# A change to a kernel

A Trainium2 kernel in raw Bass for eight cores. Each change is traced through the code before it is run; then its result is given, and at the end why.

## The inputs

From the reference program:

~~~python
kernel_name = 'mk_seq_preln_d1_jaxref_1024_ae75c6'
def setup_inputs(seed: int = 0):
    np.random.seed(seed)
    _w = jnp.asarray
    def _L0_attn_setup():
        import jax, jax.numpy as jnp
        import numpy as np
        N_HEADS = 16
        SCALE = 8.0
        key = jax.random.key(seed)
        k1, k2, k3, k4 = jax.random.split(key, 4)
        b, n, d_model, inner = (8, 2048, 1024, 1024)
        x = jax.random.normal(k1, (b, n, d_model), dtype=jnp.float32)
        Wqkv = jax.random.normal(k2, (3 * inner, d_model), dtype=jnp.float32) * (1.0 / np.sqrt(d_model))
        Wproj = jax.random.normal(k3, (d_model, inner), dtype=jnp.float32) * (1.0 / np.sqrt(inner))
        bproj = jax.random.normal(k4, (d_model,), dtype=jnp.float32) * 0.01
        return {'x': x, 'Wqkv': Wqkv, 'Wproj': Wproj, 'bproj': bproj}
    _L0_attn_in = _L0_attn_setup()
    def _L0_ffn_setup():
        import jax, jax.numpy as jnp
        import numpy as np
        HIDDEN = 1024
        INNER = 4096
        def _weight_quant(w):
            scale = 1.0 / jnp.clip(jnp.mean(jnp.abs(w)), 1e-05)
            wq = jnp.clip(jnp.round(w * scale), -1.0, 1.0) / scale
            return w + jax.lax.stop_gradient(wq - w)
        def _act_quant(x):
            scale = 127.0 / jnp.clip(jnp.max(jnp.abs(x), axis=-1, keepdims=True), 1e-05)
            xq = jnp.clip(jnp.round(x * scale), -128.0, 127.0) / scale
            return x + jax.lax.stop_gradient(xq - x)
        def _bitlinear(x, w):
            return jnp.einsum('bsi,oi->bso', _act_quant(x), _weight_quant(w))
        key = jax.random.key(seed)
        k0, k1, k2, k3 = jax.random.split(key, 4)
        x = jax.random.normal(k0, (4, 2048, HIDDEN), dtype=jnp.float32)
        w_gate = jax.random.normal(k1, (INNER, HIDDEN), dtype=jnp.float32) / np.sqrt(HIDDEN)
        w_up = jax.random.normal(k2, (INNER, HIDDEN), dtype=jnp.float32) / np.sqrt(HIDDEN)
        w_down = jax.random.normal(k3, (HIDDEN, INNER), dtype=jnp.float32) / np.sqrt(INNER)
        return {'x': x, 'w_gate': w_gate, 'w_up': w_up, 'w_down': w_down}
    _L0_ffn_in = _L0_ffn_setup()
    _d = {
        "L0_attn_x": _L0_attn_in["x"],
        "L0_attn_Wqkv": _L0_attn_in["Wqkv"],
        "L0_attn_Wproj": _L0_attn_in["Wproj"],
        "L0_attn_bproj": _L0_attn_in["bproj"],
        "L0_ffn_w_gate": _L0_ffn_in["w_gate"],
        "L0_ffn_w_up": _L0_ffn_in["w_up"],
        "L0_ffn_w_down": _L0_ffn_in["w_down"],
    }
    _x0 = _d["L0_attn_x"]
    _d["L0_attn_x"] = jax.random.normal(jax.random.fold_in(jax.random.key(seed), 1), (32, 2048, 1024), dtype=_x0.dtype)
    del _x0
    return _d
~~~

## The kernel

This version passes the check below. Parts that the changes do not touch are left out, as marked.

~~~python
import numpy as np
import ml_dtypes
import concourse.bass as bass
import concourse.mybir as mybir
from concourse.bass_utils import run_bass_kernel_spmd
# ... lines 6 to 11 stand in the diff
MAGIC = float(np.float32(1.5 * 2.0 ** 23))
NEG = -30080.0
EPS = 1e-5
D = 1024
FI = 4096
TOK = 512
NSUB = 4
NGRP = TOK // 8
# ... lines 20 to 34 left out
def build_nc(nt):
    n_tok = nt * TOK
    nc = bass.Bass("TRN2", target_bir_lowering=False)
    x_h = nc.dram_tensor("x", [n_tok, D], F32, kind="ExternalInput").ap()
    wqkvT_h = nc.dram_tensor("wqkvT", [D, 3 * D], F32, kind="ExternalInput").ap()
    wprojT_h = nc.dram_tensor("wprojT", [D, D], F32, kind="ExternalInput").ap()
    bproj_h = nc.dram_tensor("bproj", [1, D], F32, kind="ExternalInput").ap()
    wgT_h = nc.dram_tensor("wgT", [D, FI], F32, kind="ExternalInput").ap()
    wuT_h = nc.dram_tensor("wuT", [D, FI], F32, kind="ExternalInput").ap()
# ... lines 44 to 53 stand in the diff
    mask_h = nc.inline_tensor(mask_np, name="c_mask_h").ap()
    onesr_h = nc.inline_tensor(ones_row_np, name="c_onesr_h").ap()
    onesc_h = nc.inline_tensor(ones_col_np, name="c_onesc_h").ap()
# ... lines 57 to 69 stand in the diff
    with ExitStack() as ctx:
        e = ctx.enter_context
        c_id = e(nc.sbuf_tensor("c_id", [128, 128], BF16))
        c_sw = e(nc.sbuf_tensor("c_sw", [128, 128], BF16))
        c_1r = e(nc.sbuf_tensor("c_1r", [1, 128], BF16))
        c_1c = e(nc.sbuf_tensor("c_1c", [128, 1], F32))
        c_1rf = e(nc.sbuf_tensor("c_1rf", [1, 128], F32))
        wsc = e(nc.sbuf_tensor("wsc", [128, 4], F32))
# ... lines 78 to 90 stand in the diff
            "t_qkv", "c_qkvev", "t_ksw", "v_ksw",
# ... lines 92 to 116 stand in the diff
        atsb0 = e(nc.sbuf_tensor("atsb0", [128, 512], BF16))
        v8sb0 = e(nc.sbuf_tensor("v8sb0", [128, 256], BF16))
        AB = (nc.sbuf_base + 31) // 32 * 32
        KB = 1024
        def at(name, shape, dtype, off):
# ... lines 122 to 128 stand in the diff
        x_sb = [at(f"x_sb{i}", [128, 4096], F32, 64 * KB + 16 * KB * i) for i in range(2)]
        xn_tm = at("xn_tm", [128, 4096], BF16, 96 * KB)
        xn_fm = at("xn_fm", [128, 4096], BF16, 104 * KB)
        attn_fm = at("attn_fm", [128, 4096], BF16, 112 * KB)
        qt = at("qt", [128, 4096], BF16, 120 * KB)
# ... lines 134 to 149 left out
        v8sb3 = at("v8sb3", [128, 256], BF16, 196 * KB)
        s1f = [s1f0, s1f1]
        esb = [esb0, esb1]
        asb = [asb0, asb1, asb2, asb3]
        atsb = [atsb0, atsb1, atsb2, atsb3]
# ... lines 155 to 176 stand in the diff
            sync.dma_start(out=c_sw[:], in_=swap_h).then_inc(SM["s_wa"], 16)
            sync.dma_start(out=c_mask[:], in_=mask_h).then_inc(SM["s_wa"], 16)
            sync.dma_start(out=c_1r[:], in_=onesr_h).then_inc(SM["s_wa"], 16)
            sync.dma_start(out=c_1c[:], in_=onesc_h).then_inc(SM["s_wa"], 16)
            sync.dma_start(out=c_1rf[:], in_=onesrf_h).then_inc(SM["s_wa"], 16)
# ... lines 182 to 190 left out
            for j in range(NPC):
# ... lines 192 to 197 left out
                sync.dma_start(out=dstv, in_=psrc).then_inc(SM["s_st2a" if j % 2 == 0 else "s_st2b"], 16)
            for i in range(nt):
                if i >= 2:
                    sync.wait_ge(SM["v_pe"], 8 * (i - 1))
                src = x_h[i * TOK:(i + 1) * TOK, :].rearrange("(s p) d -> p s d", p=128)
                dst = x_sb[i % 2][:].rearrange("p (s d) -> p s d", s=NSUB)
# ... lines 204 to 241 stand in the diff
                        in_=wprojT_h.rearrange("(m p) f -> p m f", p=128)).then_inc(SM["s_wag"], 16)
            g.dma_start(out=bproj[:], in_=bproj_h).then_inc(SM["s_wag"], 16)
# ... lines 244 to 251 stand in the diff
                g.wait_ge(SM["v_pe"], 8 * (i + 1))
# ... lines 253 to 271 stand in the diff
            t.wait_ge(SM["s_wag"], 16 * 3)
            t.matmul(P[0][0:1, 0:NPC], c_1c[:], acc_sb[:], start=True, stop=True).then_inc(SM["t_sums"], 1)
            t.wait_ge(SM["v_scales"], 1)
            t.matmul(P[1][:, 0:3], c_1rf[0:1, :], sums_sb[0:1, 8:11], start=True, stop=True).then_inc(SM["g_bc"], 1)
            for i in range(nt):
                t.wait_ge(SM["c_xn"], i + 1)
                for b in range(8):
# ... lines 279 to 290 left out
                    for kk in range(4):
                        mc = q * 4 + kk
                        ins = t.matmul(P[[2, 3, 0, 1][b % 4]][:, kk * 128:(kk + 1) * 128],
# ... lines 294 to 299 left out
                for c in range(24):
                    if i * 24 + c >= 2:
                        t.wait_ge(SM["c_qkvev"], i * 24 + c - 1)
                    for m in range(8):
                        ins = t.matmul(P[2 + c % 2][:],
# ... lines 305 to 314 left out
                def t_at(bb):
                    ib = i * NBAT + bb
                    BA = P[6] if (bb % 2 == 0 or bb == NBAT - 1) else P[0]
# ... lines 318 to 367 left out
                for bb in range(NBAT):
                    ib = i * NBAT + bb
                    Sb = P[4 + bb % 2]
                    BV = P[7] if (bb % 2 == 0 or bb == NBAT - 1) else P[1]
# ... lines 372 to 376 left out
                    for g4 in range(4):
                        G = bb * 4 + g4
# ... lines 379 to 398 left out
                    for g4 in range(4):
                        G = bb * 4 + g4
# ... lines 401 to 403 left out
                        ins = t.matmul(BV[64:128, g4 * 64:(g4 + 1) * 64], vt[64:128, qs],
# ... lines 405 to 422 left out
                t_at(NBAT - 1)
                t_av(NBAT - 2)
# ... lines 425 to 506 stand in the diff
                sc.activation(lns[:, 24:28], lns[:, 20:24], AF.Sqrt).then_inc(SM["c_sq"], 1)
            c_sqrt(0)
            for i in range(nt):
                for b in range(8):
                    s2, q = b // 2, b % 2
                    sc.wait_ge(SM["t_xnT"], i * 8 + b + 1)
                    dst = xn_fm[:].rearrange("p (mc t) -> p mc t", mc=8)[
                        :, q * 4:(q + 1) * 4, s2 * 128:(s2 + 1) * 128]
                    srcv = P[[2, 3, 0, 1][b % 4]][:].rearrange("p (mc4 t) -> p mc4 t", mc4=4)
                    sc.copy(dst, srcv).then_inc(SM["c_xnfm"], 1)
                for c in range(24):
                    sc.wait_ge(SM["t_qkv"], i * 24 + c + 1)
                    src = P[2 + c % 2][:].rearrange("p (G tb) -> p G tb", G=NGRP)
                    if c < 8:
                        dst = qt[:].rearrange("p (G c3 tb) -> p G c3 tb", G=NGRP, c3=8)[:, :, c, :]
                        ins = sc.mul(dst, src, 0.125)
                    elif c < 16:
                        dst = kt[:].rearrange("p (G c3 tb) -> p G c3 tb", G=NGRP, c3=8)[:, :, c - 8, :]
                        ins = sc.copy(dst, src)
                    else:
                        dst = vt[:].rearrange("p (G c3 tb) -> p G c3 tb", G=NGRP, c3=8)[:, :, c - 16, :]
                        ins = sc.copy(dst, src)
# ... lines 529 to 531 left out
                def sc_atev(bb):
                    ib = i * NBAT + bb
                    BA = P[6] if (bb % 2 == 0 or bb == NBAT - 1) else P[0]
# ... lines 535 to 538 left out
                def sc_avev(bb):
                    ib = i * NBAT + bb
                    BV = P[7] if (bb % 2 == 0 or bb == NBAT - 1) else P[1]
                    sc.wait_ge(SM["t_AV"], ib + 1)
                    srcv = BV[:, 256:512].rearrange("p (g4 c8 tb) -> p g4 c8 tb", g4=4, c8=8)
                    dst = attn_fm[:].rearrange("p (c8 t) -> p c8 t", c8=8)[
                        :, :, bb * 32:(bb + 1) * 32].rearrange("p c8 (g4 tb) -> p g4 c8 tb", g4=4)
                    sc.copy(dst, srcv).then_inc(SM["c_AVev"], 1)
                for bb in range(NBAT):
                    ib = i * NBAT + bb
                    BV = P[7] if (bb % 2 == 0 or bb == NBAT - 1) else P[1]
# ... lines 550 to 554 left out
                    for g4 in range(4):
                        ins = sc.activation(esb[bb % 2][:, g4 * 128:(g4 + 1) * 128],
# ... lines 557 to 559 left out
                    ins.then_inc(SM["c_E"], 1)
                    sc.wait_ge(SM["t_V8"], ib + 1)
                    if ib >= 4:
                        sc.wait_ge(SM["t_AV"], ib - 3)
                    sc.copy(v8sb[bb % 4][:], BV[:, 0:256]).then_inc(SM["c_V8ev"], 1)
# ... lines 565 to 568 left out
                sc_atev(NBAT - 2)
                sc_avev(NBAT - 3)
# ... lines 571 to 617 stand in the diff
            STT = v.scalar_tensor_tensor
            v.wait_ge(SM["t_sums"], 1)
            v.tensor_copy(sums_sb[0:1, 0:NPC], P[0][0:1, 0:NPC])
# ... lines 621 to 625 left out
            TS(sums_sb[0:1, 51:53], sums_sb[0:1, 48:50], 1.0 / (D * FI), 1e-5, ALU.mult, ALU.max)
            TS(sums_sb[0:1, 53:54], sums_sb[0:1, 50:51], 1.0 / (FI * D), 1e-5, ALU.mult, ALU.max)
            v.drain()
            v.reciprocal(sums_sb[0:1, 8:11], sums_sb[0:1, 51:54]).then_inc(SM["v_scales"], 1)
# ... lines 630 to 635 stand in the diff
                if j >= 2:
                    v.wait_ge(SM[f"s_qo{j % 2}"], 16 * (j // 2))
                TS(qtmp[:, 0:w], stage[j % 2][:, 0:w], wsc[:, sw_col(j):sw_col(j) + 1],
                   MAGIC, ALU.mult, ALU.add).then_inc(SM["v_stg"], 1)
# ... lines 640 to 646 stand in the diff
                ro = 36 if i % 2 == 0 else 44
                v.wait_ge(SM[f"s_x{i % 2}"], 16 * (i // 2 + 1))
                for s2 in range(NSUB):
                    xs = xb[:, s2 * 1024:(s2 + 1) * 1024]
# ... lines 651 to 677 left out
                for s2 in range(NSUB):
                    ins = TS(xn_tm[:, s2 * 1024:(s2 + 1) * 1024],
# ... lines 680 to 685 left out
            for i in range(nt):
# ... lines 687 to 692 left out
                def v_s1(bb):
# ... lines 694 to 701 left out
                    v.reduce_max(lns[:, mx], s1f[bb % 2][:].rearrange("p (g c) -> p g c", g=4),
                                 axis=AX.X, negate=True).then_inc(SM["v_S2"], 1)
# ... lines 704 to 716 left out
                def v_pevac(s, pc):
# ... lines 718 to 724 left out
                    STT(xnew_sb[i % 2][:, s * 1024 + pc * 512: s * 1024 + (pc + 1) * 512],
                        (P[4 + pc] if s == 3 else P[2 + j % 2])[:], 1.0,
                        xb[:, s * 1024 + pc * 512: s * 1024 + (pc + 1) * 512],
                        ALU.mult, ALU.add).then_inc(SM["v_pe"], 1)
# ... lines 729 to 739 left out
                v_pevac(2, 0)
# ... lines 741 to 862 stand in the diff
        block.scalar(scalar_body)
# ... lines 864 to 900 left out
    nt = per_core // TOK
# ... lines 902 to 912 left out
~~~

## The check

Each version is built for the chip and then run in the instruction-level simulator with its race detector on. The run must end, and the outputs must be finite and agree with the reference within bounds. A version can fail by a data race, a semaphore race, a deadlock, NaN or inf, wrong values, a read of memory that it has not written, or a refusal by the build. The simulator fills memory that was never written with NaN and refuses most reads of bytes that still belong to an earlier tile.

## Change 1, to the kernel above

~~~diff
--- before.py
+++ after.py
@@ -6,6 +6,7 @@
 from contextlib import ExitStack
 F32 = mybir.dt.float32
 BF16 = mybir.dt.bfloat16
+FP8 = mybir.dt.float8e4
 ALU = mybir.AluOpType
 AF = mybir.ActivationFunctionType
 AX = mybir.AxisListType
@@ -44,10 +45,10 @@
     wdT_h = nc.dram_tensor("wdT", [FI, D], F32, kind="ExternalInput").ap()
     out_h = nc.dram_tensor("out", [n_tok, D], F32, kind="ExternalOutput").ap()
     xnew_h = nc.dram_tensor("xnew_scr", [n_tok, D], F32).ap()
-    hq_h = nc.dram_tensor("hq_scr", [nt * NSUB, 128, FI], BF16).ap()
-    wgq_h = nc.dram_tensor("wgq_scr", [D, FI], BF16).ap()
-    wuq_h = nc.dram_tensor("wuq_scr", [D, FI], BF16).ap()
-    wdq_h = nc.dram_tensor("wdq_scr", [FI, D], BF16).ap()
+    wgq_h = nc.dram_tensor("wgq_scr", [8, 128, FI], FP8).ap()
+    wuq_h = nc.dram_tensor("wuq_scr", [8, 128, FI], FP8).ap()
+    wdq_h = nc.dram_tensor("wdq_scr", [128, 32 * D], FP8).ap()
+    ntot = nt * NSUB
     ident_np, swap_np, mask_np, ones_row_np, ones_col_np = _consts()
     ident_h = nc.inline_tensor(ident_np, name="c_ident_h").ap()
     swap_h = nc.inline_tensor(swap_np, name="c_swap_h").ap()
@@ -57,13 +58,13 @@
     onesrf_h = nc.inline_tensor(np.ones((1, 128), dtype=np.float32), name="c_onesrf_h").ap()
     def piece_desc(j):
         if j < 8:
-            return wgT_h[j * 128:(j + 1) * 128, :], wgq_h[j * 128:(j + 1) * 128, :], FI
+            return wgT_h[j * 128:(j + 1) * 128, :], wgq_h[:, :, j * 512:(j + 1) * 512].rearrange("c p f -> p c f"), FI
         if j < 16:
             k = j - 8
-            return wuT_h[k * 128:(k + 1) * 128, :], wuq_h[k * 128:(k + 1) * 128, :], FI
+            return wuT_h[k * 128:(k + 1) * 128, :], wuq_h[:, :, k * 512:(k + 1) * 512].rearrange("c p f -> p c f"), FI
         k = j - 16
         src = wdT_h[k * 512:(k + 1) * 512, :].rearrange("(s p) f -> p s f", p=128)
-        dst = wdq_h[k * 512:(k + 1) * 512, :].rearrange("(s p) f -> p s f", p=128)
+        dst = wdq_h[:, k * 4096:(k + 1) * 4096]
         return src, dst, FI
     def sw_col(j):
         return 0 if j < 8 else (1 if j < 16 else 2)
@@ -78,13 +79,16 @@
         sums_sb = e(nc.sbuf_tensor("sums_sb", [1, 64], F32))
         acc_sb = e(nc.sbuf_tensor("acc_sb", [128, NPC], F32))
         gam = e(nc.sbuf_tensor("gam", [128, 64], F32))
-        agm = e(nc.sbuf_tensor("agm", [128, 8], F32))
+        agm = e(nc.sbuf_tensor("agm", [128, 4], F32))
+        wm127 = e(nc.sbuf_tensor("wm127", [128, 4], F32))
+        c_nhalf = e(nc.sbuf_tensor("c_nhalf", [128, 1], F32))
         lns = e(nc.sbuf_tensor("lns", [128, 72], F32))
         ln2 = e(nc.sbuf_tensor("ln2", [128, 96], F32))
         P = [e(nc.psum_tensor(f"pb{i}", [128, 512], F32)) for i in range(8)]
         sem_names = [
-            "s_wa", "s_wag", "s_stg0", "s_stg1", "s_st2a", "s_st2b", "s_qo0", "s_qo1", "s_x0", "s_x1", "s_wb1", "s_wb2",
-            "s_xno0", "s_xno1", "s_xni0", "s_xni1", "s_xni2", "s_hqo0", "s_hqo1", "s_hqia", "s_hqib", "s_xnia", "s_xnib",
+            "s_wa", "s_wag", "s_stg0", "s_stg1", "s_st2a", "s_st2b", "s_qo0", "s_qo1", "s_x0", "s_x1",
+            "s_xno0", "s_xno1", *[f"s_wg{c}" for c in range(8)], *[f"s_wu{c}" for c in range(8)],
+            *[f"s_wd{c}" for c in range(4)], *[f"s_xb{c}" for c in range(5)],
             "s_out0", "s_out1", "g_bc",
             "c_abs", "t_sums", "v_scales", "v_stg", "v_q",
             "v_st1", "c_sq", "v_ln", "c_xn", "t_xnT", "c_xnfm",
@@ -92,25 +96,11 @@
             "t_S", "v_S2", "c_E", "v_A",
             "t_At", "c_Atev", "t_V8", "c_V8ev", "t_AV", "c_AVev",
             "t_pj", "v_pe",
-            "v_st2", "c_sq2", "v_xq", "t_xqT", "c_xqfm",
-            "t_g", "c_g", "t_u", "c_u", "v_M", "v_hq", "t_hqT", "c_hqfm",
+            "v_st2", "g_rs", "v_xq", "t_xqT", "a_xq",
+            "t_g", "a_silu", "t_u", "v_m", "v_hq", "t_hqT", "a_hq",
             "t_d", "v_o",
         ]
         SM = {n: e(nc.semaphore(n)) for n in sem_names}
-        DU = {}
-        def dmax(eng, out, in_, semname):
-            ins = eng.dma_start(out=out, in_=in_).then_inc(SM[semname], 16)
-            tot = 0
-            for u in ins.ins.sync.on_update:
-                if u.id == SM[semname].num:
-                    tot += u.update_value
-            if semname in DU:
-                assert DU[semname] == tot, (semname, DU[semname], tot)
-            else:
-                DU[semname] = tot
-            return ins
-        def du(semname):
-            return DU[semname]
         s1f0 = e(nc.sbuf_tensor("s1f0", [128, 512], F32))
         esb0 = e(nc.sbuf_tensor("esb0", [128, 512], F32))
         asb0 = e(nc.sbuf_tensor("asb0", [128, 512], BF16))
@@ -122,7 +112,7 @@
             assert AB + off + _bytes(shape, dtype) <= 229344, (name, off)
             return nc.alloc_sbuf_tensor_at(name, shape, dtype, offset=AB + off)
         def _bytes(shape, dtype):
-            esz = 4 if dtype == F32 else 2
+            esz = {F32: 4, BF16: 2, FP8: 1}[dtype]
             return shape[1] * esz
         wqkvT = at("wqkvT_sb", [128, 8 * 3072], BF16, 0)
         wprojT = at("wprojT_sb", [128, 8 * 1024], BF16, 48 * KB)
@@ -155,22 +145,21 @@
         v8sb = [v8sb0, v8sb1, v8sb2, v8sb3]
         stage = [at(f"stage{i}", [128, FI], F32, 120 * KB + 16 * KB * i) for i in range(2)]
         qtmp = at("qtmp", [128, FI], F32, 152 * KB)
-        qout = [at(f"qout{i}", [128, FI], BF16, 168 * KB + 8 * KB * i) for i in range(2)]
-        wgq = at("wgq_sb", [128, 8 * FI], BF16, 0)
-        wuq = at("wuq_sb", [128, 8 * FI], BF16, 64 * KB)
-        xnsub = [at(f"xnsub{i}", [128, 1024], F32, 128 * KB + 4 * KB * i) for i in range(2)]
-        xqm = at("xqm", [128, 1024], F32, 136 * KB)
-        xq_tm = [at(f"xq_tm{i}", [128, 1024], BF16, 140 * KB + 2 * KB * i) for i in range(3)]
-        xq_fm = [at(f"xq_fm{i}", [128, 1024], BF16, 146 * KB + 2 * KB * i) for i in range(2)]
-        silug = [at(f"silug{i}", [128, 512], F32, 150 * KB + 2 * KB * i) for i in range(2)]
-        u_sb = [at(f"u_sb{i}", [128, 512], F32, 154 * KB + 2 * KB * i) for i in range(2)]
-        m_sb = at("m_sb", [128, FI], F32, 158 * KB)
-        hq_tm = at("hq_tm", [128, FI], BF16, 174 * KB)
-        hq_fm = [at(f"hq_fm{i}", [128, FI], BF16, 182 * KB + 8 * KB * i) for i in range(2)]
-        wdq = at("wdq_sb", [128, 32 * 1024], BF16, 0)
-        hq_in = [at(f"hq_in{i}", [128, FI], BF16, 64 * KB + 8 * KB * i) for i in range(2)]
-        xnsub2 = [at(f"xnsub2{i}", [128, 1024], F32, 80 * KB + 4 * KB * i) for i in range(2)]
-        out_sb = [at(f"out_sb{i}", [128, 1024], F32, 88 * KB + 4 * KB * i) for i in range(2)]
+        qjunk = at("qjunk", [128, FI], BF16, 168 * KB)
+        qout = [at(f"qout{i}", [128, FI], FP8, 168 * KB + 4 * KB * i) for i in range(2)]
+        wg_sb = [at(f"wg{c}", [128, FI], FP8, 4 * KB * c) for c in range(8)]
+        wu_sb = [at(f"wu{c}", [128, FI], FP8, 32 * KB + 4 * KB * c) for c in range(8)]
+        wd_sb = [at(f"wd{c}", [128, 8 * D], FP8, 64 * KB + 8 * KB * c) for c in range(4)]
+        m_sb = [at(f"m{i}", [128, FI], F32, 96 * KB + 16 * KB * i) for i in range(2)]
+        hq_tm = at("hq_tm", [128, FI], BF16, 128 * KB)
+        hq_fm = [at(f"hq_fm{i}", [128, FI], BF16, 136 * KB + 8 * KB * i) for i in range(2)]
+        silug = [at(f"silug{i}", [128, 512], F32, 152 * KB + 2 * KB * i) for i in range(2)]
+        xq_tm = [at(f"xq_tm{i}", [128, D], BF16, 156 * KB + 2 * KB * i) for i in range(2)]
+        xq_fm = [at(f"xq_fm{i}", [128, D], BF16, 160 * KB + 2 * KB * i) for i in range(2)]
+        xnb = [at(f"xnb{i}", [128, D], F32, 164 * KB + 4 * KB * i) for i in range(5)]
+        outb = [at(f"outb{i}", [128, D], F32, 184 * KB + 4 * KB * i) for i in range(2)]
+        xc = at("xc", [128, D], F32, 192 * KB)
+        PG, PU, PD, PT = [P[0], P[1]], [P[2], P[3]], [P[4], P[5]], [P[6], P[7]]
         block = e(nc.Block())
         def sync_body(sync):
             sync.dma_start(out=c_id[:], in_=ident_h).then_inc(SM["s_wa"], 16)
@@ -204,38 +193,37 @@
                 sync.dma_start(out=dst, in_=src).then_inc(SM[f"s_x{i % 2}"], 16)
             sync.wait_ge(SM["s_qo0"], 16 * (NPC // 2))
             sync.wait_ge(SM["s_qo1"], 16 * (NPC // 2))
+            sync.wait_ge(SM["t_qkv"], 24 * nt)
+            sync.wait_ge(SM["c_qkvev"], 24 * nt)
+            for c in range(2):
+                sync.dma_start(out=wg_sb[c][:], in_=wgq_h[c]).then_inc(SM[f"s_wg{c}"], 16)
             sync.wait_ge(SM["v_pe"], 8 * nt)
-            sync.wait_ge(SM["c_AVev"], 16 * nt)
             sync.wait_ge(SM["s_xno0"], 16 * ((nt + 1) // 2))
             sync.wait_ge(SM["s_xno1"], 16 * (nt // 2))
-            sync.dma_start(out=wgq[:].rearrange("p (m f) -> p m f", m=8),
-                           in_=wgq_h.rearrange("(m p) f -> p m f", p=128)).then_inc(SM["s_wb1"], 16)
-            sync.dma_start(out=wuq[:].rearrange("p (m f) -> p m f", m=8),
-                           in_=wuq_h.rearrange("(m p) f -> p m f", p=128)).then_inc(SM["s_wb1"], 16)
-            for i in range(nt):
-                for s in range(NSUB):
-                    k = i * NSUB + s
-                    if k >= 2:
-                        sync.wait_ge(SM["v_xq"], k - 1)
-                    sync.wait_ge(SM[f"s_xno{i % 2}"], 16 * (i // 2 + 1))
-                    src = xnew_h[i * TOK + s * 128: i * TOK + (s + 1) * 128, :]
-                    sync.dma_start(out=xnsub[k % 2][:], in_=src).then_inc(SM[f"s_xni{k % 2}"], 16)
-            sync.wait_ge(SM["s_hqo0"], 16 * (nt * NSUB // 2))
-            sync.wait_ge(SM["s_hqo1"], 16 * (nt * NSUB // 2))
-            sync.dma_start(out=wdq[:].rearrange("p (m f) -> p m f", m=32),
-                           in_=wdq_h.rearrange("(m p) f -> p m f", p=128)).then_inc(SM["s_wb2"], 16)
-            for i in range(nt):
-                for s in range(NSUB):
-                    k = i * NSUB + s
-                    if k >= 2:
-                        sync.wait_ge(SM["v_o"], 2 * (k - 1))
-                    src = xnew_h[i * TOK + s * 128: i * TOK + (s + 1) * 128, :]
-                    sync.dma_start(out=xnsub2[k % 2][:], in_=src).then_inc(SM["s_xnia" if k % 2 == 0 else "s_xnib"], 16)
-                    if k >= 2:
-                        sync.wait_ge(SM["t_d"], 2 * (k - 1))
-                    sync.wait_ge(SM[f"s_hqo{k % 2}"], 16 * (k // 2 + 1))
-                    sync.dma_start(out=hq_in[k % 2][:], in_=hq_h[k, :, :]).then_inc(SM["s_hqia" if k % 2 == 0 else "s_hqib"], 16)
+            def load_xn(k):
+                if k >= 5:
+                    sync.wait_ge(SM["v_o"], 2 * (k - 4))
+                sync.dma_start(out=xnb[k % 5][:], in_=xnew_h[k * 128:(k + 1) * 128, :]).then_inc(SM[f"s_xb{k % 5}"], 16)
+            load_xn(0)
+            for c in range(8):
+                if c >= 2:
+                    sync.dma_start(out=wg_sb[c][:], in_=wgq_h[c]).then_inc(SM[f"s_wg{c}"], 16)
+                sync.dma_start(out=wu_sb[c][:], in_=wuq_h[c]).then_inc(SM[f"s_wu{c}"], 16)
+            for k in range(1, min(3, ntot)):
+                load_xn(k)
+            for c in range(4):
+                sync.dma_start(out=wd_sb[c][:], in_=wdq_h[:, c * 8192:(c + 1) * 8192]).then_inc(SM[f"s_wd{c}"], 16)
+            for k in range(ntot + 2):
+                if k + 3 < ntot:
+                    load_xn(k + 3)
+                if k >= 2:
+                    kd = k - 2
+                    sync.wait_ge(SM["v_o"], 2 * (kd + 1))
+                    sync.dma_start(out=out_h[kd * 128:(kd + 1) * 128, :], in_=outb[kd % 2][:]).then_inc(SM[f"s_out{kd % 2}"], 16)
+            sync.wait_ge(SM["s_out0"], 16 * ((ntot + 1) // 2))
+            sync.wait_ge(SM["s_out1"], 16 * (ntot // 2))
         def gpsimd_body(g):
+            g.memset(c_nhalf[:], -0.5)
             g.dma_start(out=wqkvT[:].rearrange("p (m f) -> p m f", m=8),
                         in_=wqkvT_h.rearrange("(m p) f -> p m f", p=128)).then_inc(SM["s_wag"], 16)
             g.dma_start(out=wprojT[:].rearrange("p (m f) -> p m f", m=8),
@@ -244,8 +232,8 @@
             for j in range(NPC):
                 psrc, pdst, w = piece_desc(j)
                 outv = qout[j % 2][:, 0:w]
-                if j >= 16:
-                    outv = outv.rearrange("p (s f) -> p s f", s=4)
+                if j < 16:
+                    outv = outv.rearrange("p (c f) -> p c f", c=8)
                 g.wait_ge(SM["v_q"], j + 1)
                 g.dma_start(out=pdst, in_=outv).then_inc(SM[f"s_qo{j % 2}"], 16)
             for i in range(nt):
@@ -253,19 +241,10 @@
                 dst = xnew_h[i * TOK:(i + 1) * TOK, :].rearrange("(s p) d -> p s d", p=128)
                 srcv = xnew_sb[i % 2][:].rearrange("p (s d) -> p s d", s=NSUB)
                 g.dma_start(out=dst, in_=srcv).then_inc(SM[f"s_xno{i % 2}"], 16)
-            for i in range(nt):
-                for s in range(NSUB):
-                    k = i * NSUB + s
-                    g.wait_ge(SM["c_hqfm"], 8 * (k + 1))
-                    g.dma_start(out=hq_h[k, :, :], in_=hq_fm[k % 2][:]).then_inc(SM[f"s_hqo{k % 2}"], 16)
-            for i in range(nt):
-                for s in range(NSUB):
-                    k = i * NSUB + s
-                    g.wait_ge(SM["v_o"], 2 * (k + 1))
-                    dst = out_h[i * TOK + s * 128: i * TOK + (s + 1) * 128, :]
-                    g.dma_start(out=dst, in_=out_sb[k % 2][:]).then_inc(SM[f"s_out{k % 2}"], 16)
-            g.wait_ge(SM["s_out0"], 16 * (nt * NSUB // 2))
-            g.wait_ge(SM["s_out1"], 16 * (nt * NSUB // 2))
+            for k in range(ntot):
+                g.wait_ge(SM["v_st2"], k + 1)
+                g.tensor_tensor(ln2[:, 48 * (k % 2) + 3:48 * (k % 2) + 4], ln2[:, 48 * (k % 2) + 2:48 * (k % 2) + 3],
+                                c_nhalf[:], ALU.pow).then_inc(SM["g_rs"], 1)
         def tensor_body(t):
             t.wait_ge(SM["c_abs"], NPC)
             t.wait_ge(SM["s_wa"], 16 * 6)
@@ -425,82 +404,89 @@
                 t_av(NBAT - 1)
                 t_proj(3, 0)
                 t_proj(3, 1)
-            t.wait_ge(SM["s_wb1"], 32)
-            ntot_t = nt * NSUB
-            def xqT(k):
+            def xqT(k, b):
                 t.wait_ge(SM["v_xq"], k + 1)
-                for b in range(2):
-                    if k >= 2:
-                        t.wait_ge(SM["c_hqfm"], 8 * (k - 1))
-                    for kk in range(4):
-                        j = b * 4 + kk
-                        ins = t.matmul(P[6 + b][:, kk * 128:(kk + 1) * 128],
-                                       xq_tm[k % 3][:, j * 128:(j + 1) * 128], c_id[:],
-                                       start=True, stop=True)
-                    ins.then_inc(SM["t_xqT"], 1)
-            xqT(0)
-            def hqT(k, b):
-                t.wait_ge(SM["v_hq"], 2 * k + (1 if b < 4 else 2))
-                if b < 2 and k + 1 < ntot_t:
-                    t.wait_ge(SM["c_xqfm"], 2 * (k + 1) + 1 + b)
-                elif k * 8 + b >= 2:
-                    t.wait_ge(SM["c_hqfm"], k * 8 + b - 1)
+                if k >= 2:
+                    t.wait_ge(SM["a_hq"], 8 * (k - 2) + 7 + b)
+                elif k == 1:
+                    t.wait_ge(SM["a_xq"], b + 1)
                 for kk in range(4):
                     j = b * 4 + kk
-                    ins = t.matmul(P[6 + b % 2][:, kk * 128:(kk + 1) * 128],
-                                   hq_tm[:, j * 128:(j + 1) * 128], c_id[:],
-                                   start=True, stop=True)
+                    ins = t.matmul(PT[b][:, kk * 128:(kk + 1) * 128],
+                                   xq_tm[k % 2][:, j * 128:(j + 1) * 128], c_id[:], start=True, stop=True)
+                ins.then_inc(SM["t_xqT"], 1)
+            def hqT(k, b):
+                t.wait_ge(SM["v_hq"], 4 * k + b // 2 + 1)
+                if b >= 2:
+                    t.wait_ge(SM["a_hq"], 8 * k + b - 1)
+                elif k + 1 < ntot:
+                    t.wait_ge(SM["a_xq"], 2 * (k + 1) + b + 1)
+                else:
+                    t.wait_ge(SM["a_hq"], 8 * (k - 1) + 7 + b)
+                for kk in range(4):
+                    j = b * 4 + kk
+                    ins = t.matmul(PT[b % 2][:, kk * 128:(kk + 1) * 128],
+                                   hq_tm[:, j * 128:(j + 1) * 128], c_id[:], start=True, stop=True)
                 ins.then_inc(SM["t_hqT"], 1)
-            for i in range(nt):
-                for s in range(NSUB):
-                    k = i * NSUB + s
-                    t.wait_ge(SM["c_xqfm"], 2 * (k + 1))
-                    for pc in range(8):
-                        jg = k * 8 + pc
-                        if jg >= 3:
-                            t.wait_ge(SM["c_g"], jg - 2)
-                        for m in range(8):
-                            ins = t.matmul(P[[2, 3, 0][jg % 3]][:],
-                                           xq_fm[k % 2][:, m * 128:(m + 1) * 128],
-                                           wgq[:, m * FI + pc * 512: m * FI + (pc + 1) * 512],
-                                           start=(m == 0), stop=(m == 7))
-                        ins.then_inc(SM["t_g"], 1)
-                        if jg >= 3:
-                            t.wait_ge(SM["c_u"], jg - 2)
-                        for m in range(8):
-                            ins = t.matmul(P[[4, 5, 1][jg % 3]][:],
-                                           xq_fm[k % 2][:, m * 128:(m + 1) * 128],
-                                           wuq[:, m * FI + pc * 512: m * FI + (pc + 1) * 512],
-                                           start=(m == 0), stop=(m == 7))
-                        ins.then_inc(SM["t_u"], 1)
-                        if k >= 1:
-                            hqT(k - 1, pc)
-                    if k + 1 < ntot_t:
-                        xqT(k + 1)
-            for b in range(8):
-                hqT(ntot_t - 1, b)
-            t.wait_ge(SM["s_wb2"], 16)
-            for i in range(nt):
-                for s in range(NSUB):
-                    k = i * NSUB + s
-                    t.wait_ge(SM["s_hqia" if k % 2 == 0 else "s_hqib"], 16 * (k // 2 + 1))
-                    for pc in range(2):
-                        j = k * 2 + pc
-                        if j >= 4:
-                            t.wait_ge(SM["v_o"], j - 3)
-                        for m in range(32):
-                            ins = t.matmul(P[j % 4][:],
-                                           hq_in[k % 2][:, m * 128:(m + 1) * 128],
-                                           wdq[:, m * 1024 + pc * 512: m * 1024 + (pc + 1) * 512],
-                                           start=(m == 0), stop=(m == 31))
-                        ins.then_inc(SM["t_d"], 1)
+            def gate(k, pc):
+                jg = k * 8 + pc
+                if pc == 0:
+                    t.wait_ge(SM["a_xq"], 2 * (k + 1))
+                if k == 0:
+                    t.wait_ge(SM[f"s_wg{pc}"], 16)
+                if jg >= 2:
+                    t.wait_ge(SM["a_silu"], jg - 1)
+                for m in range(8):
+                    ins = t.matmul(PG[jg % 2][:], xq_fm[k % 2][:, m * 128:(m + 1) * 128],
+                                   wg_sb[pc][:, m * 512:(m + 1) * 512], start=(m == 0), stop=(m == 7))
+                ins.then_inc(SM["t_g"], 1)
+            def up(k, pc):
+                jg = k * 8 + pc
+                if k == 0:
+                    t.wait_ge(SM[f"s_wu{pc}"], 16)
+                if jg >= 2:
+                    t.wait_ge(SM["v_m"], jg - 1)
+                for m in range(8):
+                    ins = t.matmul(PU[jg % 2][:], xq_fm[k % 2][:, m * 128:(m + 1) * 128],
+                                   wu_sb[pc][:, m * 512:(m + 1) * 512], start=(m == 0), stop=(m == 7))
+                ins.then_inc(SM["t_u"], 1)
+            def down(k, pc):
+                pcd, q = pc // 4, pc % 4
+                if pc == 0:
+                    t.wait_ge(SM["a_hq"], 8 * (k + 1))
+                if k == 0:
+                    t.wait_ge(SM[f"s_wd{q}"], 16)
+                if q == 0 and k >= 1:
+                    t.wait_ge(SM["v_o"], 2 * (k - 1) + pcd + 1)
+                for m in range(8 * q, 8 * q + 8):
+                    ins = t.matmul(PD[pcd][:], hq_fm[k % 2][:, m * 128:(m + 1) * 128],
+                                   wd_sb[q][:, (m - 8 * q) * 1024 + pcd * 512:(m - 8 * q) * 1024 + (pcd + 1) * 512],
+                                   start=(m == 0), stop=(m == 31))
+                if q == 3:
+                    ins.then_inc(SM["t_d"], 1)
+            xqT(0, 0)
+            xqT(0, 1)
+            for k in range(ntot + 2):
+                for pc in range(8):
+                    if k < ntot:
+                        gate(k, pc)
+                    if pc == 7 and k + 1 < ntot:
+                        xqT(k + 1, 0)
+                        xqT(k + 1, 1)
+                    if k < ntot:
+                        up(k, pc)
+                    if 2 <= k:
+                        down(k - 2, pc)
+                    if 1 <= k <= ntot and 3 <= pc <= 6:
+                        hqT(k - 1, 2 * (pc - 3))
+                        hqT(k - 1, 2 * (pc - 3) + 1)
         def scalar_body(sc):
             for j in range(NPC):
                 _, _, w = piece_desc(j)
                 sc.wait_ge(SM[f"s_stg{j % 2}"], 16 * (j // 2 + 1))
                 if j > 0:
                     sc.drain()
-                sc.activation(qout[0][:, 0:w], stage[j % 2][:, 0:w], AF.Abs,
+                sc.activation(qjunk[:, 0:w], stage[j % 2][:, 0:w], AF.Abs,
                               accum_out=acc_sb[:, j:j + 1]).then_inc(SM["c_abs"], 1)
             def c_sqrt(i):
                 sc.wait_ge(SM["v_st1"], i + 1)
@@ -571,47 +557,37 @@
                 sc_atev(NBAT - 1)
                 sc_avev(NBAT - 2)
                 sc_avev(NBAT - 1)
-            ntot = nt * NSUB
-            def sq2(kq):
-                L = (kq % 2) * 48
-                sc.wait_ge(SM["v_st2"], kq + 1)
-                sc.activation(ln2[:, L + 3:L + 4], ln2[:, L + 2:L + 3], AF.Sqrt).then_inc(SM["c_sq2"], 1)
-            sq2(0)
-            if ntot > 1:
-                sq2(1)
-            def sc_hqev(kq, b):
-                sc.wait_ge(SM["t_hqT"], kq * 8 + b + 1)
-                if kq >= 2:
-                    sc.wait_ge(SM[f"s_hqo{kq % 2}"], 16 * (kq // 2))
-                sc.copy(hq_fm[kq % 2][:, b * 512:(b + 1) * 512],
-                        P[6 + b % 2][:]).then_inc(SM["c_hqfm"], 1)
-            def xq_evacs(k):
+            sc.wait_ge(SM["s_xno0"], 16 * ((nt + 1) // 2))
+            sc.wait_ge(SM["s_xno1"], 16 * (nt // 2))
+            def xq_ev(k, b):
+                sc.wait_ge(SM["t_xqT"], 2 * k + b + 1)
                 if k >= 2:
                     sc.wait_ge(SM["t_u"], 8 * (k - 1))
-                for b in range(2):
-                    sc.wait_ge(SM["t_xqT"], k * 2 + b + 1)
-                    sc.copy(xq_fm[k % 2][:, b * 512:(b + 1) * 512], P[6 + b][:]).then_inc(SM["c_xqfm"], 1)
-            xq_evacs(0)
-            for i in range(nt):
-                for s in range(NSUB):
-                    k = i * NSUB + s
-                    if k + 2 < ntot:
-                        sq2(k + 2)
-                    for pc in range(8):
-                        jg = k * 8 + pc
-                        sc.wait_ge(SM["t_g"], jg + 1)
-                        if jg >= 2:
-                            sc.wait_ge(SM["v_M"], jg - 1)
-                        sc.activation(silug[jg % 2][:], P[[2, 3, 0][jg % 3]][:], AF.Silu,
-                                      scale=agm[:, k % 4:k % 4 + 1]).then_inc(SM["c_g"], 1)
-                        sc.wait_ge(SM["t_u"], jg + 1)
-                        sc.copy(u_sb[jg % 2][:], P[[4, 5, 1][jg % 3]][:]).then_inc(SM["c_u"], 1)
-                        if k >= 1:
-                            sc_hqev(k - 1, pc)
-                    if k + 1 < ntot:
-                        xq_evacs(k + 1)
-            for b in range(8):
-                sc_hqev(ntot - 1, b)
+                sc.copy(xq_fm[k % 2][:, b * 512:(b + 1) * 512], PT[b][:]).then_inc(SM["a_xq"], 1)
+            def hq_ev(k, b):
+                sc.wait_ge(SM["t_hqT"], 8 * k + b + 1)
+                if k >= 2:
+                    sc.wait_ge(SM["t_d"], 2 * (k - 1))
+                sc.copy(hq_fm[k % 2][:, b * 512:(b + 1) * 512], PT[b % 2][:]).then_inc(SM["a_hq"], 1)
+            def silu(k, pc):
+                jg = k * 8 + pc
+                sc.wait_ge(SM["t_g"], jg + 1)
+                if jg >= 2:
+                    sc.wait_ge(SM["v_m"], jg - 1)
+                sc.activation(silug[jg % 2][:], PG[jg % 2][:], AF.Silu,
+                              scale=agm[:, 2 * (k % 2):2 * (k % 2) + 1]).then_inc(SM["a_silu"], 1)
+            xq_ev(0, 0)
+            xq_ev(0, 1)
+            for k in range(ntot + 1):
+                for pc in range(8):
+                    if 1 <= k and 4 <= pc <= 7:
+                        hq_ev(k - 1, 2 * (pc - 4))
+                        hq_ev(k - 1, 2 * (pc - 4) + 1)
+                    if k < ntot:
+                        silu(k, pc)
+                    if pc == 7 and k + 1 < ntot:
+                        xq_ev(k + 1, 0)
+                        xq_ev(k + 1, 1)
         def vector_body(v):
             TS = v.tensor_scalar
             TT = v.tensor_tensor
@@ -630,6 +606,9 @@
             v.wait_ge(SM["g_bc"], 1)
             v.tensor_copy(wsc[:, 0:3], P[1][:, 0:3])
             v.drain()
+            v.reciprocal(wm127[:, 0:3], wsc[:, 0:3])
+            v.drain()
+            TS(wm127[:, 0:2], wm127[:, 0:2], 1.0 / 127.0, None, ALU.mult)
             for j in range(NPC):
                 _, _, w = piece_desc(j)
                 v.wait_ge(SM["s_st2a" if j % 2 == 0 else "s_st2b"], 16 * (j // 2 + 1))
@@ -640,7 +619,7 @@
                 v.drain()
                 TS(qtmp[:, 0:w], qtmp[:, 0:w], MAGIC, None, ALU.subtract)
                 v.drain()
-                TS(qout[j % 2][:, 0:w], qtmp[:, 0:w], -1.0, 1.0, ALU.max, ALU.min).then_inc(SM["v_q"], 1)
+                TS(qout[j % 2][:, 0:w], qtmp[:, 0:w], -1.0, 1.0, ALU.max, ALU.min, saturate=False).then_inc(SM["v_q"], 1)
                 v.drain()
             def v_ln(i):
                 xb = x_sb[i % 2]
@@ -741,122 +720,89 @@
                 v_pevac(2, 1)
                 v_pevac(3, 0)
                 v_pevac(3, 1)
-            ntot = nt * NSUB
-            def b1_stats(k):
-                L = (k % 2) * 48
-                xs = xnsub[k % 2]
-                v.wait_ge(SM[f"s_xni{k % 2}"], 16 * (k // 2 + 1))
-                if k >= 2:
-                    v.wait_ge(SM["c_sq2"], k - 1)
-                v.drain()
+            def ln_stats(k):
+                L = 48 * (k % 2)
+                xs = xnb[k % 5]
+                v.wait_ge(SM[f"s_xb{k % 5}"], 16 * (k // 5 + 1))
                 v.bn_stats(ln2[:, L + 20:L + 26], xs[:, 0:512])
                 v.bn_stats(ln2[:, L + 26:L + 32], xs[:, 512:1024])
                 v.drain()
                 v.bn_aggr(ln2[:, L + 0:L + 2], ln2[:, L + 20:L + 32])
                 v.drain()
-                TS(ln2[:, L + 2:L + 3], ln2[:, L + 1:L + 2], EPS, None, ALU.add)
-                v.reduce_max(ln2[:, L + 7:L + 8], xs[:], axis=AX.X)
-                v.tensor_reduce(ln2[:, L + 8:L + 9], xs[:], AX.X, ALU.min).then_inc(SM["v_st2"], 1)
-            def b1_rest(k):
-                L = (k % 2) * 48
-                xs = xnsub[k % 2]
-                v.wait_ge(SM["c_sq2"], k + 1)
-                v.reciprocal(ln2[:, L + 4:L + 5], ln2[:, L + 3:L + 4])
-                v.drain()
-                TT(ln2[:, L + 5:L + 6], ln2[:, L + 4:L + 5], ln2[:, L + 4:L + 5], ALU.mult)
-                v.drain()
-                TT(ln2[:, L + 18:L + 19], ln2[:, L + 5:L + 6], ln2[:, L + 2:L + 3], ALU.mult)
-                v.drain()
-                TS(ln2[:, L + 19:L + 20], ln2[:, L + 18:L + 19], -0.5, 1.5, ALU.mult, ALU.add)
-                v.drain()
-                TT(ln2[:, L + 6:L + 7], ln2[:, L + 4:L + 5], ln2[:, L + 19:L + 20], ALU.mult)
-                v.drain()
-                TT(ln2[:, L + 9:L + 10], ln2[:, L + 7:L + 8], ln2[:, L + 0:L + 1], ALU.subtract)
-                TT(ln2[:, L + 10:L + 11], ln2[:, L + 0:L + 1], ln2[:, L + 8:L + 9], ALU.subtract)
-                v.drain()
-                TT(ln2[:, L + 11:L + 12], ln2[:, L + 9:L + 10], ln2[:, L + 10:L + 11], ALU.max)
-                v.drain()
-                TT(ln2[:, L + 12:L + 13], ln2[:, L + 11:L + 12], ln2[:, L + 6:L + 7], ALU.mult)
-                v.drain()
-                TS(ln2[:, L + 13:L + 14], ln2[:, L + 12:L + 13], 1e-5, None, ALU.max)
-                v.drain()
-                v.reciprocal(ln2[:, L + 14:L + 15], ln2[:, L + 13:L + 14])
-                v.drain()
-                TS(ln2[:, L + 15:L + 16], ln2[:, L + 14:L + 15], 127.0, None, ALU.mult)
-                v.drain()
-                TT(ln2[:, L + 16:L + 17], ln2[:, L + 6:L + 7], ln2[:, L + 15:L + 16], ALU.mult)
-                v.drain()
-                STT(ln2[:, L + 17:L + 18], ln2[:, L + 0:L + 1], -1.0, ln2[:, L + 16:L + 17], ALU.mult, ALU.mult)
-                v.drain()
-                TS(ln2[:, L + 10:L + 11], ln2[:, L + 17:L + 18], 1.0, MAGIC, ALU.mult, ALU.add)
-                if k >= 4:
-                    v.wait_ge(SM["c_g"], 8 * (k - 3))
-                TT(ln2[:, L + 18:L + 19], ln2[:, L + 15:L + 16], wsc[:, 0:1], ALU.mult)
-                TT(ln2[:, L + 19:L + 20], ln2[:, L + 15:L + 16], wsc[:, 1:2], ALU.mult)
-                v.drain()
-                v.reciprocal(agm[:, k % 4:k % 4 + 1], ln2[:, L + 18:L + 19])
-                v.reciprocal(agm[:, 4 + k % 4:5 + k % 4], ln2[:, L + 19:L + 20])
-                if k >= 3:
-                    v.wait_ge(SM["t_xqT"], 2 * (k - 2))
-                TS(xqm[:], xs[:], ln2[:, L + 16:L + 17], ln2[:, L + 10:L + 11], ALU.mult, ALU.add)
-                v.drain()
-                TS(xq_tm[k % 3][:], xqm[:], MAGIC, None, ALU.subtract).then_inc(SM["v_xq"], 1)
-            def b1_m(k):
-                L = (k % 2) * 48
-                for pc in range(8):
-                    jg = k * 8 + pc
-                    v.wait_ge(SM["c_u"], jg + 1)
-                    v.wait_ge(SM["c_g"], jg + 1)
-                    STT(m_sb[:, pc * 512:(pc + 1) * 512], u_sb[jg % 2][:],
-                        agm[:, 4 + k % 4:5 + k % 4], silug[jg % 2][:],
-                        ALU.mult, ALU.mult).then_inc(SM["v_M"], 1)
-                    v.drain()
-                    v.reduce_max(ln2[:, L + 32 + pc:L + 33 + pc],
-                                 m_sb[:, pc * 512:(pc + 1) * 512],
-                                 axis=AX.X, apply_absolute_value=True)
+                TS(ln2[:, L + 2:L + 3], ln2[:, L + 1:L + 2], EPS, None, ALU.add).then_inc(SM["v_st2"], 1)
+                TS(xc[:], xs[:], ln2[:, L + 0:L + 1], None, ALU.subtract)
+            def act_quant(k):
+                L = 48 * (k % 2)
+                v.drain()
+                v.reduce_max(ln2[:, L + 4:L + 5], xc[:], axis=AX.X, apply_absolute_value=True)
+                v.wait_ge(SM["g_rs"], k + 1)
+                v.drain()
+                TT(ln2[:, L + 5:L + 6], ln2[:, L + 4:L + 5], ln2[:, L + 3:L + 4], ALU.mult)
+                v.drain()
+                TS(ln2[:, L + 6:L + 7], ln2[:, L + 5:L + 6], 1e-5, None, ALU.max)
+                v.drain()
+                v.reciprocal(ln2[:, L + 7:L + 8], ln2[:, L + 6:L + 7])
+                TS(agm[:, 2 * (k % 2):2 * (k % 2) + 2], wm127[:, 0:2], ln2[:, L + 6:L + 7], None, ALU.mult)
+                v.drain()
+                TS(ln2[:, L + 8:L + 9], ln2[:, L + 7:L + 8], 127.0, ln2[:, L + 3:L + 4], ALU.mult, ALU.mult)
+                v.drain()
+                TS(xc[:], xc[:], ln2[:, L + 8:L + 9], MAGIC, ALU.mult, ALU.add)
+                if k >= 2:
+                    v.wait_ge(SM["t_xqT"], 2 * (k - 1))
+                v.drain()
+                TS(xq_tm[k % 2][:], xc[:], MAGIC, None, ALU.subtract).then_inc(SM["v_xq"], 1)
+            def h_mul(k, pc):
+                jg = k * 8 + pc
+                L = 48 * (k % 2)
+                v.wait_ge(SM["t_u"], jg + 1)
+                v.wait_ge(SM["a_silu"], jg + 1)
+                ms = m_sb[k % 2][:, pc * 512:(pc + 1) * 512]
+                STT(ms, PU[jg % 2][:], agm[:, 2 * (k % 2) + 1:2 * (k % 2) + 2], silug[jg % 2][:],
+                    ALU.mult, ALU.mult).then_inc(SM["v_m"], 1)
+                v.drain()
+                v.reduce_max(ln2[:, L + 32 + pc:L + 33 + pc], ms, axis=AX.X, apply_absolute_value=True)
+            def h_scale(k):
+                L = 48 * (k % 2)
                 v.drain()
                 v.reduce_max(ln2[:, L + 40:L + 41], ln2[:, L + 32:L + 40], axis=AX.X)
                 v.drain()
-                TS(ln2[:, L + 41:L + 42], ln2[:, L + 40:L + 41], 1e-5, None, ALU.max)
+                TS(ln2[:, L + 41:L + 42], ln2[:, L + 40:L + 41], 1e-5, 1.0 / 127.0, ALU.max, ALU.mult)
                 v.drain()
                 v.reciprocal(ln2[:, L + 42:L + 43], ln2[:, L + 41:L + 42])
-                v.drain()
-                TS(ln2[:, L + 43:L + 44], ln2[:, L + 42:L + 43], 127.0, None, ALU.mult)
-                v.drain()
-                TT(ln2[:, L + 44:L + 45], ln2[:, L + 43:L + 44], wsc[:, 2:3], ALU.mult)
-                v.drain()
-                v.reciprocal(gam[:, k:k + 1], ln2[:, L + 44:L + 45])
+                TT(gam[:, k:k + 1], ln2[:, L + 41:L + 42], wm127[:, 2:3], ALU.mult)
+                v.drain()
+            def h_quant(k, q):
+                L = 48 * (k % 2)
+                ms = m_sb[k % 2][:, q * 1024:(q + 1) * 1024]
+                TS(ms, ms, ln2[:, L + 42:L + 43], MAGIC, ALU.mult, ALU.add)
                 if k >= 1:
                     v.wait_ge(SM["t_hqT"], 8 * k)
-                for hh in range(2):
-                    hs = slice(hh * 2048, (hh + 1) * 2048)
-                    TS(m_sb[:, hs], m_sb[:, hs], ln2[:, L + 43:L + 44], MAGIC, ALU.mult, ALU.add)
-                    v.drain()
-                    TS(hq_tm[:, hs], m_sb[:, hs], MAGIC, None, ALU.subtract).then_inc(SM["v_hq"], 1)
-                    v.drain()
-            b1_stats(0)
-            b1_rest(0)
-            if ntot > 1:
-                b1_stats(1)
-                b1_rest(1)
-            for k in range(ntot):
-                if k + 2 < ntot:
-                    b1_stats(k + 2)
-                    b1_rest(k + 2)
-                b1_m(k)
-            for i in range(nt):
-                for s in range(NSUB):
-                    k = i * NSUB + s
-                    v.wait_ge(SM["s_xnia" if k % 2 == 0 else "s_xnib"], 16 * (k // 2 + 1))
-                    for pc in range(2):
-                        j = k * 2 + pc
-                        v.wait_ge(SM["t_d"], j + 1)
-                        if k >= 2 and pc == 0:
-                            v.wait_ge(SM[f"s_out{k % 2}"], 16 * (k // 2))
-                        STT(out_sb[k % 2][:, pc * 512:(pc + 1) * 512],
-                            P[j % 4][:], gam[:, k:k + 1],
-                            xnsub2[k % 2][:, pc * 512:(pc + 1) * 512],
-                            ALU.mult, ALU.add).then_inc(SM["v_o"], 1)
+                v.drain()
+                TS(hq_tm[:, q * 1024:(q + 1) * 1024], ms, MAGIC, None, ALU.subtract).then_inc(SM["v_hq"], 1)
+            def out_ev(k, pcd):
+                v.wait_ge(SM["t_d"], 2 * k + pcd + 1)
+                if k >= 2 and pcd == 0:
+                    v.wait_ge(SM[f"s_out{k % 2}"], 16 * (k // 2))
+                STT(outb[k % 2][:, pcd * 512:(pcd + 1) * 512], PD[pcd][:], gam[:, k:k + 1],
+                    xnb[k % 5][:, pcd * 512:(pcd + 1) * 512], ALU.mult, ALU.add).then_inc(SM["v_o"], 1)
+            ln_stats(0)
+            act_quant(0)
+            for k in range(ntot + 3):
+                for pc in range(8):
+                    if pc == 0 and k >= 3:
+                        out_ev(k - 3, 1)
+                    if 1 <= k <= ntot and pc <= 3:
+                        h_quant(k - 1, pc)
+                    if pc == 4 and k + 1 < ntot:
+                        ln_stats(k + 1)
+                    if pc == 5 and k + 1 < ntot:
+                        act_quant(k + 1)
+                    if k < ntot:
+                        h_mul(k, pc)
+                    if pc == 4 and 2 <= k <= ntot + 1:
+                        out_ev(k - 2, 0)
+                if k < ntot:
+                    h_scale(k)
         block.sync(sync_body)
         block.gpsimd(gpsimd_body)
         block.tensor(tensor_body)
~~~

### Trace

1. Hunks in order.
- `FP8` is added.
- `hq_h` goes; `wgq_h`, `wuq_h` become [8,128,4096] FP8 and `wdq_h` [128,32768] FP8.
- `piece_desc` gets new destinations.
- `agm` shrinks to 4 columns; `wm127`, `c_nhalf` and new semaphores are added; `dmax` goes.
- `_bytes` covers FP8.
- New SBUF map: `qjunk`, `qout`, `wg_sb`, `wu_sb`, `wd_sb`, `m_sb`, `xnb`, `outb`, `xc`; banks PG=P0,1, PU=P2,3, PD=P4,5, PT=P6,7.
- Sync: weight loads in pieces, `load_xn`, output stores.
- GpSimd: memset, rearranged `outv`, a `pow` loop.
- Tensor, scalar and vector: one fused FFN pipeline; Abs writes `qjunk`; `wm127` is computed; `saturate=False` on the FP8 write.

2. Sizes. 32×2048/8 = 8192 tokens per core, so nt=16 and ntot=64; `gam` has 64 columns. NPC=24. `xc` ends at 196 KiB, and the earlier `v8sb3` at 196 KiB ends above it. `agm` saves 16 bytes; `wm127` and `c_nhalf` add 20. Growth is small. About 78 semaphores, under the 256 on the core, of which some are reserved.

3. Layouts. Piece j<8 holds rows j·128.. of `wgT`; column c·512+f goes to `wgq_h[c, p, j*512+f]`. `gate` reads `wg_sb[pc][:, m*512:(m+1)*512]`: K-chunk m, column block pc. This matches. `wdq_h[p, (4k+s)*1024+f]` is K-chunk 4k+s; `wd_sb[q]` holds chunks 8q..8q+7, indexed by `(m - 8*q)*1024`. This matches too. The values −1, 0, 1 are exact in fp8.

4. Scales. `wm127[:,0:2]` = mean|w|/127, and `agm` = amax·mean/127, the gate and up dequant. `gam` = (max/127)·mean|wd|, since column 2 is left unscaled. xq = round(xc·127·rstd/amax). The arithmetic agrees with the reference. `TS(wm127...)` has no drain after it, but the piece loop drains before any read.

5. Legality. The matmuls pair a bf16 stationary operand with an fp8 moving one; GpSimd uses `ALU.pow`; `saturate=False` is a new keyword. The Trainium skill does not say whether these are accepted. `h_mul` and `out_ev` take one PSUM tensor input each. GpSimd touches only SBUF. A refusal cannot be shown from the code.

6. Early `wg_sb[0..1]` load, bytes 0–8 KiB over `wqkvT`. Sync waits `t_qkv >= 24*nt` and `c_qkvev >= 24*nt`, so all QKV matmuls have finished. `s_qo0`, `s_qo1` at 192 cover the DRAM source. All other loads follow `v_pe >= 128` and `s_xno0/1 >= 128`. The removed `c_AVev` wait is covered if `t_proj` waits for the AV evacuation; those lines are left out.

7. `qjunk` aliases `qout[0..1]` at 168–176 KiB. `qout` is written after `t_sums`, which follows `c_abs >= NPC`. Ordered.

8. `c_nhalf`: is the `pow` read ordered after the memset? `g.memset(c_nhalf[:], -0.5)` carries no `then_inc`, and no drain follows it in the printed lines. Between it and the first `pow` GpSimd issues only DMAs and waits (`v_q`, `v_pe`, `v_st2`). Those semaphores are raised by the vector engine, which never waits on the memset. The completion of these DMAs says nothing about the memset's write. So the `pow` at k=0 reads `c_nhalf` with program order as its only link. The Trainium skill, page "GPSIMD Engine Reference", states that a Pool instruction's completion gates only what waits on its semaphore and does not hold back the next Pool instruction. Each core here reads its own partitions, so the silicon risk is small. The kernel still drains between every other same-engine write and read, which points to a detector that demands such an edge. This read has none.

9. `xc` write after read. `act_quant(k)` ends by reading `xc`; `ln_stats(k+1)` writes it after several drains. `act_quant` opens with `v.drain()`. The column L+0 read in `ln_stats` follows a drain. Closed.

10. `ln2[L+2]`, `[L+3]`. Vector writes L+2 for k+2 after waiting `g_rs >= k+2` in `act_quant(k+1)`, so `pow(k)` is done. `pow(k+2)` writes L+3 after `v_st2 >= k+3`, raised after drains that follow the reads in `act_quant(k)`. Ordered.

11. `agm` parity. `act_quant(k+1)` at (k, pc=5) writes the columns read by `silu(k-1,*)`. Vector already waited `a_silu >= 8k+5` in `h_mul(k,4)`. `silu(k,0)` follows `t_g`, `a_xq`, `t_xqT`, `v_xq`, raised after a drain past the `agm` write. Closed.

12. PT banks. `xqT(1,b)` waits `a_xq >= b+1`. `xqT(k,b)` runs at iteration k−1, pc=7; the last writer is `hqT(k-2, 6+b)`, evacuated at `a_hq = 8(k-2)+7+b`, which is the wait. `hqT(0,0)` at iteration 1 waits `a_xq >= 3`, the evacuation of `xqT(1,0)`. The last, `hqT(63,0)`, waits `a_hq >= 503`, that of `hqT(62,6)`. PE writes at iteration k, pc=3 land in banks 6 and 7, each behind its own reader. Correct.

13. PG, PU, PD. `gate` waits `a_silu >= jg-1` and `up` waits `v_m >= jg-1`. `down(k,0)` waits `v_o >= 2k-1` = `out_ev(k-1,0)`; `down(k,4)` waits `v_o >= 2k` = `out_ev(k-1,1)`. The order of `v_o` is (0,0), (0,1), (1,0), so the counts agree. First use against attention: `xqT(0,0)` follows `v_xq`, which follows the vector's last `v_pevac`. `start=(m==0)` opens each group in its own bank.

14. Deadlock. PE at (k,3) needs `v_hq >= 4(k-1)+1`; vector's `h_quant(k-1,0)` waits `t_hqT >= 8(k-1)`, complete an iteration earlier. PE (k,4) `hqT(k-1,2)` needs `hq_ev(k-1,0)`, at scalar (k,4), after `silu(k,3)`, which needs `v_m` of (k,1). `hq_ev(k-1)` needs `t_d >= 2(k-2)`, from `down(k-3,7)` in iteration k−1. PE (k,7) `xqT` needs `hq_ev(k-1,6..7)`, ahead of `silu(k,7)` on scalar, and `act_quant(k+1)` at vector (k,5). `down(k-2,0)` needs `out_ev(k-3,0)` from iteration k−1. No cycle.

15. Sync loop. `load_xn(5)` at k=2 waits `v_o >= 2`, `out_ev(0,1)` at vector iteration 3, pc=0; it is needed at iteration 4. The store of kd waits `v_o >= 2(kd+1)`; `out_ev(k,0)` waits `s_out >= 16*(k//2)`. Each DMA semaphore of this loop has one transfer in flight. `ln_stats` reads `xnb` behind `s_xb`. Consistent.

16. `hq_tm` rewrite waits `t_hqT >= 8k`; `m_sb` alternates with drains between; `h_scale` ends in a drain; `hq_fm` rewrite waits `t_d`. `outb` rewrites are two iterations and many drains apart.

17. Weighing. The pipeline's cross-engine waits all close, and the layouts and scales agree. A build refusal over mixed dtypes or `pow` is possible but unsupported by any stated rule. The one printed gap is the `c_nhalf` write and its read on GpSimd, with no semaphore or drain between them on any schedule. The forecast is a data race reported at the first `pow`.

Verdict before the run: it fails with a data race (chance of passing: 36 in 100).

### Result

The version failed with a data race.

~~~text
RaceCondition: Single-core race (core 0)
READ(c_nhalf) without proper synchronization with prior op WRITE(c_nhalf) which is Pool instruction #5, but this READ is only synchronized with Pool instructions through #4.
Prior Instruction I-528 :  PL Memset out=[dt.float32@c_nhalf_set:[[1, 128], [1, 1]]] mode=Const constant=3204448256 
Current Instruction I-613 :  PL TensorTensor out=[dt.float32@ln2_set+3:[[96, 128], [1, 1]]] in=[dt.float32@ln2_set+2:[[96, 128], [1, 1]], dt.float32@c_nhalf_set:[[1, 128], [1, 1]]] op=AluOpType.pow  update:S[g_rs]++1
~~~

## Trying a fix

Step 8 found it: I-528, Pool instruction #5, is `g.memset(c_nhalf[:], -0.5)`, and I-613 is the `pow` that raises `g_rs`, synchronized only through Pool #4. The memset needs its own completion count, `g_nh`, awaited once before the `pow` loop.

~~~diff
--- before.py
+++ after.py
@@ -99,5 +99,5 @@
             "v_st2", "g_rs", "v_xq", "t_xqT", "a_xq",
             "t_g", "a_silu", "t_u", "v_m", "v_hq", "t_hqT", "a_hq",
-            "t_d", "v_o",
+            "t_d", "v_o", "g_nh",
         ]
         SM = {n: e(nc.semaphore(n)) for n in sem_names}
@@ -224,5 +224,5 @@
             sync.wait_ge(SM["s_out1"], 16 * (ntot // 2))
         def gpsimd_body(g):
-            g.memset(c_nhalf[:], -0.5)
+            g.memset(c_nhalf[:], -0.5).then_inc(SM["g_nh"], 1)
             g.dma_start(out=wqkvT[:].rearrange("p (m f) -> p m f", m=8),
                         in_=wqkvT_h.rearrange("(m p) f -> p m f", p=128)).then_inc(SM["s_wag"], 16)
@@ -242,4 +242,5 @@
                 srcv = xnew_sb[i % 2][:].rearrange("p (s d) -> p s d", s=NSUB)
                 g.dma_start(out=dst, in_=srcv).then_inc(SM[f"s_xno{i % 2}"], 16)
+            g.wait_ge(SM["g_nh"], 1)
             for k in range(ntot):
                 g.wait_ge(SM["v_st2"], k + 1)
~~~

The memset raises `g_nh` at completion and GpSimd waits for 1 before any `pow`, so every read of `c_nhalf` follows the write. The count is raised once and never reused, so it adds no deadlock or semaphore race, and the semaphore total stays below the 256 on the core, of which some are reserved. The `ln2` exchanges already pass through `v_st2` and `g_rs`. What remains is a fault that the first hid, in the aliased buffers, or values outside the bounds. A pass is likely. Chance of passing: 82 in 100.

The patched version passed the check.

The pass confirms that the wait on `g_nh` orders the memset before every `pow`, and that no further fault stops the check; the patched version was not run on a chip. The patch cures the fault with one count and one wait. Nothing of the change is given up, and since the wait stands after the DMA issues and just before the `pow` loop, it holds back no DMA.

## Why change 1 failed

The deciding rule is the detector's, read from the message: program order on Pool does not count as an edge between a write and a later read. A completion count that is waited for does. The original kernel has no `c_nhalf` and no Pool compute instruction in its printed lines, so nothing there needed the edge.

On a chip, likely only the checker objects (not run). The Trainium skill, page "GPSIMD Engine Reference", measures stale reads for partitions that a different Q7 core wrote, whereas here each core reads its own 16 partitions, and the whole attention phase lies between write and read. The message is stricter than that page.

The trace in hindsight. The forecast was right, and step 8 decided it. The "About 78 semaphores" of step 2 are 81 by the printed names, and 82 in the patched version, still under the 256 on the core, of which some are reserved.

Step 8's view of what the detector demands was inferred from the kernel's other drains; the message confirms it. The doubts of step 5 (fp8 moving operand, `ALU.pow` on GpSimd, `saturate=False`) are settled for the build and the simulator, since the patched version keeps all three and passed; on a chip, not run. Step 6 rested on left-out `t_proj` lines, step 2 on an unprinted `NPC` and per-core split. The trace named no second fault, and the run of the patched version showed none.

To carry over. When a change adds a constant that is `memset` on GpSimd and read later by a GpSimd compute instruction, look for a drain or a semaphore wait tied to the memset itself. DMAs and waits on other engines' semaphores in between do not order the pair for the race detector, however far apart the two stand, unless the engine that raises them is itself ordered after the memset's completion.
